# A change to a kernel

A Trainium2 kernel in raw Bass. Each change is traced through the code before it is run; then its result is given, and at the end why.

## The inputs

From the reference program:

~~~python
kernel_name = 'mk_xattn_seq_d4_seqx_r8_858b66'
~~~

The reference program's inputs, by name, type and shape:

~~~text
x: float32 [1, 1024, 128]
ctx_1024: float32 [1, 6404, 128]
mask_1x1xSxS_bk0: bool [1, 1, 1024, 1024]
L0_xattn_attn_norm_w: float32 [128]
L0_xattn_to_qkv_w: float32 [128, 3072]
L0_xattn_to_out_w: float32 [1024, 128]
L0_xattn_persist_mem: float32 [16, 16, 64]
L0_xattn_mem_pool_norm_w: float32 [128]
L0_xattn_to_mem_tokens_w: float32 [128, 128]
L0_xattn_ff_norm_w: float32 [128]
L0_xattn_ff_w1: float32 [128, 682]
L0_xattn_ff_b1: float32 [682]
L0_xattn_ff_w2: float32 [341, 128]
L0_xattn_ff_b2: float32 [128]
L1_xattn_Wq: float32 [128, 128]
L1_xattn_bq: float32 [128]
L1_xattn_Wk: float32 [128, 128]
L1_xattn_bk: float32 [128]
L1_xattn_Wv: float32 [128, 128]
L1_xattn_bv: float32 [128]
L1_xattn_Wo: float32 [128, 128]
L1_xattn_bo: float32 [128]
L1_xattn_W1: float32 [128, 512]
L1_xattn_b1: float32 [512]
L1_xattn_W2: float32 [512, 128]
L1_xattn_b2: float32 [128]
L2_xattn_Wq: float32 [128, 128]
L2_xattn_Wk: float32 [128, 128]
L2_xattn_Wv: float32 [128, 128]
L2_xattn_Wo: float32 [128, 128]
L2_xattn_bo: float32 [128]
L2_xattn_ln_gamma: float32 [128]
L2_xattn_ln_beta: float32 [128]
L3_xattn_sa_wq: float32 [128, 128]
L3_xattn_sa_bq: float32 [128]
L3_xattn_sa_wk: float32 [128, 128]
L3_xattn_sa_bk: float32 [128]
L3_xattn_sa_wv: float32 [128, 128]
L3_xattn_sa_bv: float32 [128]
L3_xattn_sa_wo: float32 [128, 128]
L3_xattn_sa_bo: float32 [128]
L3_xattn_ca_wq: float32 [128, 128]
L3_xattn_ca_bq: float32 [128]
L3_xattn_ca_wk: float32 [128, 128]
L3_xattn_ca_bk: float32 [128]
L3_xattn_ca_wv: float32 [128, 128]
L3_xattn_ca_bv: float32 [128]
L3_xattn_ca_wo: float32 [128, 128]
L3_xattn_ca_bo: float32 [128]
L3_xattn_ff_w1: float32 [128, 512]
L3_xattn_ff_b1: float32 [512]
L3_xattn_ff_w2: float32 [512, 128]
L3_xattn_ff_b2: float32 [128]
L3_xattn_ln1_g: float32 [128]
L3_xattn_ln1_b: float32 [128]
L3_xattn_ln2_g: float32 [128]
L3_xattn_ln2_b: float32 [128]
L3_xattn_ln3_g: float32 [128]
L3_xattn_ln3_b: float32 [128]
~~~

## The kernel

This version passes the check below. Parts that the changes do not touch are left out, as marked.

~~~python
from contextlib import ExitStack
import numpy as np
import concourse.bass as bass
from concourse import mybir
F32 = mybir.dt.float32
BF16 = mybir.dt.bfloat16
U8 = mybir.dt.uint8
ACT = mybir.ActivationFunctionType
ALU = mybir.AluOpType
AX = mybir.AxisListType
P = 128
N = 1024
C = 128
H = 16
HD = C // H
M = 6404
# ... lines 17 to 19 left out
LAST_KEYS = M - (NTILE - 1) * P
# ... lines 21 to 27 left out
QT = N // P
HALF = 512
KRING = 3
KEY_DMAS = 16 * NPART
WV = HD + 1
# ... lines 33 to 44 left out
QBLOCK = 256
LAG = 2
BIG = 1.0e30
PAIR_OF_ONES = float(np.uint32(0x3F803F80).view(np.float32))
SCALE = 1.0 / np.sqrt(np.float32(HD))
DH = 64
SEG = 64
NEX = 32
WK = SEG + NEX
# ... lines 54 to 60 left out
VECS = ["L0_xattn_attn_norm_w", "L0_xattn_mem_pool_norm_w", "L0_xattn_ff_norm_w", "L0_xattn_ff_b2",
# ... lines 62 to 72 left out
        self.ctx = ctx
# ... lines 74 to 87 left out
def scope_tools(k, ctx):
    nc = k.nc
    def sb(text, shape, dt=F32):
        return ctx.enter_context(nc.sbuf_tensor(k.name(text), shape, dt))
    def ps(text, shape):
        return ctx.enter_context(nc.psum_tensor(k.name(text), shape, F32))
    def sem(text):
        k.phase_sems.append(ctx.enter_context(nc.semaphore(k.name(text))))
        return k.phase_sems[-1]
    return sb, ps, sem
def open_phase(k, ctx):
    used, k.phase_sems = k.phase_sems, []
    def clear():
        with k.nc.Block() as block:
            @block.gpsimd
            def _(pool):
                for s in used:
                    pool.sem_clear(s)
    ctx.push(lambda failed, *_: None if failed else clear())
    return ctx.enter_context(k.nc.Block())
def linear(k, pieces, evacuate, on="vector", beside=None, beside_vector=None):
    nc = k.nc
    with ExitStack() as ctx:
        sb, ps, sem = scope_tools(k, ctx)
        banks = [ps("product", [P, HALF]) for _ in range(4)]
# ... lines 113 to 115 left out
        block = ctx.enter_context(nc.Block())
        @block.tensor
        def _(pe):
            for n, (rows, cols, pairs) in enumerate(pieces):
                if n >= 4:
                    pe.wait_ge(bank_free, base + n - 3)
                for i, (w, a) in enumerate(pairs):
                    mm = pe.matmul(banks[n % 4][0:rows, 0:cols], w, a, start=(i == 0), stop=(i == len(pairs) - 1))
                mm.then_inc(product_ready, 1)
# ... lines 125 to 130 left out
            def _(dve):
                beside_vector(dve)
        if beside is not None:
            @block.gpsimd
            def _(pool):
                beside(pool)
        if on == "vector":
            @block.vector
            def _(dve):
                take(dve)
        else:
            @block.scalar
            def _(act):
                take(act)
def steps(k, on, fns):
    nc = k.nc
    with ExitStack() as ctx:
        _, _, sem = scope_tools(k, ctx)
# ... lines 149 to 151 left out
        block = ctx.enter_context(nc.Block())
# ... lines 153 to 159 left out
            def _(dve):
                chain(dve)
        else:
            @block.scalar
            def _(act):
                chain(act)
def halves(out_rows, w, a):
    return [(out_rows, HALF, [(w, a[:, c * HALF:(c + 1) * HALF])]) for c in range(2)]
def cols(a, n, w=HALF):
    return a[:, n * w:(n + 1) * w]
def rms_norm(k, x, w, out, squares, root, n=N):
    nc = k.nc
    width = min(n, HALF)
    parts = range(n // width)
    with ExitStack() as ctx:
        _, ps, sem = scope_tools(k, ctx)
        bank = [ps("mean", [P, HALF]) for _ in parts]
        squared = sem("squared")
        mean_ready = sem("mean_ready")
        root_ready = sem("root_ready")
        inverted = sem("inverted")
        block = open_phase(k, ctx)
        @block.tensor
        def _(pe):
            for c in parts:
                pe.wait_ge(squared, c + 1)
                pe.matmul(bank[c][:, 0:width], k.mean_w[:], cols(squares, c, width), start=True, stop=True)\
                  .then_inc(mean_ready, 1)
        @block.scalar
        def _(act):
            for c in parts:
                act.activation(cols(squares, c, width), cols(x, c, width), ACT.Square).then_inc(squared, 1)
            for c in parts:
                act.wait_ge(mean_ready, c + 1)
                act.activation(cols(root, c, width), bank[c][:, 0:width], ACT.Sqrt, bias=k.eps[:, 0:1])\
                   .then_inc(root_ready, 1)
        @block.vector
        def _(dve):
            for c in parts:
                dve.wait_ge(root_ready, c + 1)
                dve.reciprocal(cols(root, c, width), cols(root, c, width)).then_inc(inverted, 1)
# ... lines 201 to 206 stand in the diff
        sb, ps, sem = scope_tools(k, ctx)
# ... lines 208 to 219 stand in the diff
            @block.gpsimd
            def _(pool):
                beside(pool)
        @block.tensor
        def _(pe):
            for c in range(2):
# ... lines 226 to 233 stand in the diff
                act.wait_ge(centred_ready, c + 1)
# ... lines 235 to 241 stand in the diff
        @block.vector
        def _(dve):
            for c in range(2):
                dve.wait_ge(mean_ready, c + 1)
# ... lines 246 to 255 stand in the diff
    k.x = sb("x", [P, N])
    k.ctx_t = sb("context", [P, M])
    k.vecs = sb("vectors", [P, len(VECS)])
    k.squares = sb("squares", [P, len(SQUARES), P])
    k.mean_w = sb("mean_w", [P, P])
    k.ident = sb("ident", [P, P])
    k.ident_b = sb("ident_b", [P, P], BF16)
    k.eps = sb("eps", [P, 2])
    k.queries = sb("queries", [P, H * N], BF16)
    k.v = {n: k.vecs[:, i:i + 1] for i, n in enumerate(VECS)}
    k.w = {n: k.squares[:, i, :] for i, n in enumerate(SQUARES)}
    k.last_bias = sb("last_bias", [P, 3])
    with ExitStack() as ctx:
        _, _, sem = scope_tools(k, ctx)
        loaded = [sem("loaded") for _ in range(3)]
        constant = sem("constant")
        block = open_phase(k, ctx)
        @block.sync
        def _(sp):
            for i, (dst, src) in enumerate([(k.x[:], d["x_t"]), (k.vecs[:], d["vecs"]), (k.ident[:], d["ident"])]):
                sp.dma_start(dst, src).then_inc(loaded[i], 16)
            for s in loaded:
                sp.wait_ge(s, 16)
        @block.vector
        def _(dve):
            dve.memset(k.mean_w[:], 1.0 / C)
            dve.memset(k.eps[:, 0:1], RMS_EPS)
            dve.memset(k.eps[:, 1:2], LN_EPS)
            dve.wait_ge(loaded[2], 16)
            dve.tensor_copy(k.ident_b[:], k.ident[:]).then_inc(constant, 1)
            dve.wait_ge(constant, 1)
def start_loads(k, named):
    with ExitStack() as ctx:
        for name, _, _ in named:
            k.arrived[name] = k.ctx.enter_context(k.nc.semaphore(k.name("arrived_" + name)))
        block = ctx.enter_context(k.nc.Block())
        @block.sync
        def _(sp):
            for name, dst, src in named:
                sp.dma_start(dst, src).then_inc(k.arrived[name], 16)
def await_loads(k, *names):
    with ExitStack() as ctx:
        block = ctx.enter_context(k.nc.Block())
        @block.sync
        def _(sp):
            for name in names:
                sp.wait_ge(k.arrived[name], 16)
def windowed_layer(k, d, k_parts):
    sb, _, _ = scope_tools(k, k.ctx)
    ff0 = {"w_o": sb("w_o", [P, H, C]), "w1": sb("w1", [P, 2 * DFF]), "w2": sb("w2", [P, 3, C]), "b1": sb("b1", [P, 6])}
    qp = k.queries[:].bitcast(F32).rearrange("p (h n) -> p h n", n=N)
    with ExitStack() as lctx:
        sb, _, _ = scope_tools(k, lctx)
# ... lines 309 to 315 left out
    k.key_ring = scope_tools(k, k.ctx)[0]("key_ring", [P, KRING * M], BF16)
# ... lines 317 to 326 left out
def load_first_keys(k, layer, base, k_parts):
    with ExitStack() as ctx:
        block = ctx.enter_context(k.nc.Block())
        @block.sync
        def _(sp):
            for h in range(2):
                load_keys(k, sp, h, base, k_parts, k.first_keys[layer])
def windowed_projections(k, d, ff0, mask, qp, kp, kx, vs, vx, k_parts):
    nc = k.nc
    with ExitStack() as lctx:
        sb, _, _ = scope_tools(k, lctx)
# ... lines 338 to 341 left out
        xn = sb("x_normed", [P, N])
        t1 = sb("t1", [P, N])
        t2 = sb("t2", [P, N])
        pool = sb("pooled", [P, 4])
        mem_tok = sb("mem_token", [P, NEX])
        start_loads(k, [
            ("w_qkv", w_qkv[:], d["w_qkv"]), ("w_swap", w_swap[:], d["w_swap"]), ("cos", cos[:], d["cos"]),
            ("sin", sin[:], d["sin"]), ("context", k.ctx_t[:], d["ctx_t"]),
            ("squares", k.squares[:], d["squares"].rearrange("w p n -> p w n")),
            ("mask", mask[:], d["window_mask"]), ("persist_k", kx[:, :, 16:NEX], d["persist_k"]),
            ("persist_v", vx[:], d["persist_v"]),
            ("w_o_even", ff0["w_o"][0:DH], d["w_out0"].rearrange("(h r) n -> r h n", r=DH)),
            ("w_o_odd", ff0["w_o"][DH:P], d["w_out0"].rearrange("(h r) n -> r h n", r=DH)),
# ... lines 355 to 361 stand in the diff
        wv = w_qkv[:, 2 * H * DH:3 * H * DH]
        project_values_and_keys(k, xn, wv, vs, k.w["L1_xattn_Wk"], k.v["L1_xattn_bk"], k_parts,
                                beside_vector=lambda dve: dve.reduce_sum(pool[:, 0:1], k.ctx_t[:, 0:M], AX.X))
        steps(k, "vector", [lambda e: e.tensor_scalar(pool[:, 1:2], pool[:, 0:1], 1.0 / M, None, ALU.mult)])
        rms_norm(k, pool[:, 1:2], k.v["L0_xattn_mem_pool_norm_w"], pool[:, 0:1], pool[:, 2:3], pool[:, 3:4], n=1)
        linear(k, [(P, 1, [(k.w["L0_xattn_to_mem_tokens_w"], pool[:, 0:1])])],
               lambda e, n, b: e.tensor_copy(mem_tok[:, 0:16], b.to_broadcast([P, 16])),
               beside=lambda g: g.memset(mem_tok[:, 16:NEX], 0.0))
        linear(k, [(P, 16, [(w_qkv[:, H * DH + P * p:H * DH + P * (p + 1)], mem_tok[:, 0:16])])
                   for p in range(NPAIR)],
               lambda e, n, b: e.tensor_copy(kx[:, n, 0:16], b))
        project_extra_values(k, mem_tok, wv, vx)
def chunk_width(c):
# ... lines 375 to 379 left out
def project_values_and_keys(k, xn, wv, vs, wk, bk, k_parts, beside_vector):
    nc = k.nc
    with ExitStack() as ctx:
        sb, ps, sem = scope_tools(k, ctx)
        bank = [ps("v_product", [P, HALF]) for _ in range(4)]
        kbank = [ps("k_product", [P, CHUNK]) for _ in range(4)]
# ... lines 386 to 395 left out
        block = open_phase(k, ctx)
        @block.tensor
        def _(pe):
            def values(g):
                if g >= 4:
                    pe.wait_ge(copied, g - 3)
                for half in range(2):
                    mm = pe.matmul(bank[g % 4][DH * half:DH * (half + 1), :], xn[:, SEG * g:SEG * (g + 1)],
                                   wv[:, HALF * half:HALF * (half + 1)], start=True, stop=True)
                mm.then_inc(projected, 1)
# ... lines 406 to 415 left out
        def _(act):
            def middle_part(c):
                act.wait_ge(rest_ready, c + 1)
                w = chunk_width(c)
                act.activation(part[:, 1, c % 3, 0:w], rest[:, c % 3, 0:w], ACT.Copy).then_inc(middle, 1)
            for g in range(NSEG):
                if g < NCHUNK:
                    act.wait_ge(k_product, g + 1)
                    if g >= 3:
                        act.wait_ge(stored[g % 3], 16 * NPART * (g // 3))
                    w = chunk_width(g)
                    act.activation(part[:, 0, g % 3, 0:w], kbank[g % 4][:, 0:w], ACT.Identity, bias=bk).then_inc(high, 1)
                act.wait_ge(projected, g + 1)
                act.activation(vs[:, g, :], bank[g % 4][:], ACT.Copy).then_inc(copied, 1)
                if g < NCHUNK:
                    middle_part(g)
# ... lines 432 to 450 left out
        def _(sp):
            for c in range(NCHUNK):
                sp.wait_ge(high, c + 1)
                sp.wait_ge(middle, c + 1)
                sp.wait_ge(low, c + 1)
                store_key_terms(sp, k_parts, part, c, c % 3, stored[c % 3])
            for b in range(3):
                sp.wait_ge(stored[b], 16 * NPART * len(range(b, NCHUNK, 3)))
def project_extra_values(k, mem_tok, wv, vx):
    nc = k.nc
    with ExitStack() as ctx:
        _, ps, sem = scope_tools(k, ctx)
        bank = ps("v_extra_product", [P, HALF])
        projected = sem("projected")
        block = open_phase(k, ctx)
        @block.tensor
        def _(pe):
            for half in range(2):
                mm = pe.matmul(bank[DH * half + NEX:DH * (half + 1), :], mem_tok[:], wv[:, HALF * half:HALF * (half + 1)],
                               start=True, stop=True)
            mm.then_inc(projected, 1)
        @block.vector
        def _(dve):
            dve.wait_ge(projected, 1)
            for half in range(2):
                rows = slice(DH * half + NEX, DH * (half + 1))
                dve.tensor_tensor(vx[rows, :], bank[rows, :], vx[rows, :], ALU.add)
def project_rotary(k, w_qkv, w_swap, xn, cos, sin, qp, kp):
    nc = k.nc
    jobs = [(kind, p, c) for p in range(H // 2) for kind in range(2) for c in range(2)]
    with ExitStack() as ctx:
        sb, ps, sem = scope_tools(k, ctx)
        plain = [ps("plain", [P, HALF]) for _ in range(2)]
        swapped = [ps("swapped", [P, HALF]) for _ in range(2)]
# ... lines 485 to 489 left out
        block = open_phase(k, ctx)
        @block.tensor
        def _(pe):
            for n, (kind, p, c) in enumerate(jobs):
                if n >= 2:
                    pe.wait_ge(turned, 2 * (n - 1))
                o = kind * H * DH + P * p
                pe.matmul(plain[n % 2][:], w_qkv[:, o:o + P], cols(xn, c), start=True, stop=True)
                pe.matmul(swapped[n % 2][:], w_swap[:, o:o + P], cols(xn, c), start=True, stop=True)\
                    .then_inc(projected, 1)
        @block.vector
        def _(dve):
            for n, (kind, p, c) in enumerate(jobs):
                dve.wait_ge(projected, n + 1)
                if n >= 2:
                    dve.wait_ge(summed, n - 1)
                dve.tensor_tensor(by_cos[:, n % 2, :], plain[n % 2][:], cols(cos, c), ALU.mult).then_inc(turned, 1)
                dve.tensor_tensor(by_sin[:, n % 2, :], swapped[n % 2][:], cols(sin, c), ALU.mult).then_inc(turned, 1)
        @block.gpsimd
        def _(pool):
            for n, (kind, p, c) in enumerate(jobs):
                pool.wait_ge(turned, 2 * (n + 1))
                if kind == 0:
                    out, parts = cols(qp[:, p, :], c), (by_cos[:, n % 2, :], by_sin[:, n % 2, :])
                else:
                    out, parts = cols(kp[:, p, :], c), (by_cos[:, n % 2, :], by_sin[:, n % 2, :])
                pool.tensor_tensor(out, parts[0], parts[1], ALU.add).then_inc(summed, 1)
def windowed_attention(k, qp, kp, kx, vs, vx, mask):
    nc = k.nc
    with ExitStack() as ctx:
        sb, ps, sem = scope_tools(k, ctx)
        score = [ps("score", [P, QT, P]) for _ in range(2)]
        pt_own = ps("pt_own", [P, HALF])
        pt_ext = ps("pt_extra", [P, HALF])
        o_bank = [ps("o", [P, HALF]) for _ in range(2)]
        pr = sb("probs", [P, 2, 2, QT, WK])
        pn = sb("probs_normed", [P, 2, QT, 2, P])
        nmax = sb("neg_max", [P, 2, 2, QT])
        tot = sb("total", [P, 2, 2, QT])
        inv = sb("inverse", [P, 2, 2, QT])
# ... lines 530 to 543 left out
        block = open_phase(k, ctx)
# ... lines 545 to 548 left out
        def normalise(eng, p, x):
            own_cols, ext_cols = slice(DH * x, DH * (x + 1)), slice(DH * x + NEX, DH * (x + 1))
            factor = inv[:, p % 2, x, :].unsqueeze(2)
            eng.tensor_tensor(pn[:, p % 2, :, 0, own_cols], pr[:, p % 2, x, :, 0:SEG],
                              factor.to_broadcast([P, QT, SEG]), ALU.mult)
            return eng.tensor_tensor(pn[:, p % 2, :, 1, ext_cols], pr[:, p % 2, x, :, SEG:WK],
                                     factor.to_broadcast([P, QT, NEX]), ALU.mult)
        @block.tensor
        def _(pe):
            def scores(p, c):
                if p >= 1 and c == 0:
                    pe.wait_ge(masked_ready, 2 * p)
                for t in range(4 * c, 4 * (c + 1)):
# ... lines 562 to 566 left out
                    for x in range(2):
                        mm = pe.matmul(score[x][:, t, SEG:WK], qp[head(x), p, P * t:P * (t + 1)], kx[head(x), p, :],
                                       start=True, stop=True)
                if c == 1:
                    mm.then_inc(scores_ready, 1)
            def turn(p, c):
# ... lines 573 to 577 left out
                for t in range(4):
                    pe.transpose(pt_own[:, P * t:P * (t + 1)], pn[:, p % 2, 4 * c + t, 0, :], k.ident[:])
                    mm = pe.transpose(pt_ext[:, P * t:P * (t + 1)], pn[:, p % 2, 4 * c + t, 1, :], k.ident[:])
                mm.then_inc(turned, 1)
            def values(p, c):
# ... lines 583 to 595 left out
                for par in range(2):
                    for x in range(2):
                        rows = extra(x)
                        mm = pe.matmul(o_bank[x][SEG * par:SEG * (par + 1), 4 * SEG * c:4 * SEG * (c + 1)],
# ... lines 600 to 602 left out
                mm.then_inc(o_ready, 1)
# ... lines 604 to 616 left out
        def _(dve):
            m3 = mask[:].unsqueeze(1).to_broadcast([P, QT, WK])
            def mask_and_maximum(p):
# ... lines 620 to 623 left out
                for x in range(2):
                    dve.scalar_tensor_tensor(out=pr[:, p % 2, x, :, :], in0=score[x][:, :, 0:WK], scalar=float(DH) ** -0.5,
                                             in1=m3, op0=ALU.mult, op1=ALU.add).then_inc(masked_ready, 1)
# ... lines 627 to 630 left out
            def normalise_pair(p):
                for x in range(2):
                    dve.wait_ge(exp_ready, QT * (2 * p + x + 1))
                    if x == 1 and p >= 2:
                        dve.wait_ge(probs_odd, p - 1)
                    dve.reciprocal(inv[:, p % 2, x, :], tot[:, p % 2, x, :]).then_inc(inv_ready, 1)
# ... lines 637 to 655 left out
        def _(pool):
            pool.memset(pn[:], 0.0).then_inc(cleared, 1)
            pool.wait_ge(cleared, 1)
            for p in range(NPAIR):
                pool.wait_ge(inv_ready, 2 * (p + 1))
                if p >= 2:
                    pool.wait_ge(turned, 2 * (p - 1))
                normalise(pool, p, 1).then_inc(probs_odd, 1)
        @block.scalar
        def _(act):
            def exps(p, x):
# ... lines 667 to 669 left out
                for t in range(QT):
                    act.activation(pr[:, p % 2, x, t, :], pr[:, p % 2, x, t, :], ACT.Exp, bias=nmax[:, p % 2, x, t:t + 1],
# ... lines 672 to 688 left out
def project_windowed(k, w_o, o_pairs, k_parts, ones_row):
    nc = k.nc
    with ExitStack() as ctx:
        _, ps, sem = scope_tools(k, ctx)
        bank = [ps("o_product", [P, HALF]) for _ in range(2)]
        projected = sem("projected")
        filled = sem("filled")
        block = open_phase(k, ctx)
        @block.gpsimd
        def _(pool):
            for half in range(2):
                pool.memset(k.key_ring[64 * half + 32:64 * half + 64, 0:KRING * N].bitcast(F32), PAIR_OF_ONES)\
                    .then_inc(filled, 1)
        @block.sync
        def _(sp):
            sp.wait_ge(filled, 2)
            for half in range(2):
                row = 64 * half + KROWS
                sp.dma_start(k.key_ring[row:row + 1, :].bitcast(F32), ones_row).then_inc(k.first_keys[0], 16)
            for h in range(2):
                load_keys(k, sp, h, 0, k_parts, k.first_keys[0])
        @block.tensor
        def _(pe):
            for h in range(H):
                for par in range(2):
                    rows = slice(SEG * par, SEG * (par + 1))
                    mm = pe.matmul(bank[par][:], w_o[rows, h, :], o_pairs[rows, h // 2, HALF * (h % 2):HALF * (h % 2 + 1)],
                                   start=(h == 0), stop=(h == H - 1))
            mm.then_inc(projected, 1)
        @block.vector
        def _(dve):
            x4 = k.x[:].rearrange("p (t s n) -> p t s n", s=2, n=SEG)
            dve.wait_ge(projected, 1)
            for par in range(2):
                dve.tensor_tensor(x4[:, :, par, :], bank[par][:].rearrange("p (t n) -> p t n", n=SEG), x4[:, :, par, :],
                                  ALU.add)
def gated_ffn(k, ff0, o_pairs, k_parts, ones_row):
    nc = k.nc
    with ExitStack() as lctx:
        sb, _, _ = scope_tools(k, lctx)
        w_o, w1, w2, b1 = (ff0[n] for n in ("w_o", "w1", "w2", "b1"))
        t1, t2, xn = sb("t1", [P, N]), sb("t2", [P, N]), sb("x_normed", [P, N])
        gate = sb("gate", [P, 3, N])
# ... lines 732 to 738 stand in the diff
               lambda e, n, b: e.activation(gate[0:b.shape[0], jobs[n][0], HALF * jobs[n][1]:HALF * (jobs[n][1] + 1)],
                                            b, ACT.Silu, bias=b1[0:b.shape[0], 3 + jobs[n][0]:4 + jobs[n][0]]),
               on="scalar")
        linear(k, [(FFT[g][1], HALF, [(w1[:, FFT[g][0]:FFT[g][0] + FFT[g][1]], cols(xn, c))]) for g, c in jobs],
               lambda e, n, b: e.scalar_tensor_tensor(
                   out=gated[0:b.shape[0], jobs[n][0], HALF * jobs[n][1]:HALF * (jobs[n][1] + 1)], in0=b,
                   scalar=b1[0:b.shape[0], jobs[n][0]:jobs[n][0] + 1],
                   in1=gate[0:b.shape[0], jobs[n][0], HALF * jobs[n][1]:HALF * (jobs[n][1] + 1)],
                   op0=ALU.add, op1=ALU.mult))
        linear(k, [(P, HALF, [(w2[0:FFT[g][1], g, :], gated[0:FFT[g][1], g, HALF * c:HALF * (c + 1)]) for g in range(3)])
                   for c in range(2)],
               lambda e, n, b: e.scalar_tensor_tensor(out=cols(k.x, n), in0=b, scalar=k.v["L0_xattn_ff_b2"],
                                                      in1=cols(k.x, n), op0=ALU.add, op1=ALU.add))
def query_terms(k, src, w, bias, q_rows, rows_of, rest_fetched, whole=False):
    nc = k.nc
    with ExitStack() as ctx:
        sb, ps, sem = scope_tools(k, ctx)
        bank = [ps("q_product", [P, HALF]) for _ in range(2)]
# ... lines 757 to 760 left out
        scaled = sem("scaled")
# ... lines 762 to 767 left out
        block = open_phase(k, ctx)
        @block.tensor
        def _(pe):
            for c in range(2):
                pe.matmul(bank[c][:], w, cols(src, c), start=True, stop=True).then_inc(projected, 1)
        @block.scalar
        def _(act):
            for c in range(2):
                act.wait_ge(scaled, c + 1)
                act.activation(cols(part[0], c), cols(qf, c), ACT.Copy).then_inc(high, 1)
            for c in range(2):
                act.wait_ge(rest_ready, c + 1)
                act.activation(cols(part[1], c), cols(rest, c), ACT.Copy).then_inc(middle, 1)
            for p, ready in enumerate((high, middle, low)):
                act.wait_ge(ready, 2)
                store_query_rows(act, q_rows, part, p, 1, stored)
        @block.vector
        def _(dve):
            for c in range(2):
                dve.wait_ge(projected, c + 1)
                if bias is None:
                    dve.tensor_scalar(cols(qf, c), bank[c][:], float(SCALE), None, ALU.mult).then_inc(scaled, 1)
                else:
                    dve.tensor_scalar(cols(qf, c), bank[c][:], bias, float(SCALE), ALU.add, ALU.mult)\
                       .then_inc(scaled, 1)
            for c in range(2):
                dve.wait_ge(high, c + 1)
                dve.tensor_tensor(cols(rest, c), cols(qf, c), cols(part[0], c), ALU.subtract).then_inc(rest_ready, 1)
            for c in range(2):
                dve.wait_ge(middle, c + 1)
                dve.tensor_tensor(cols(part[2], c), cols(rest, c), cols(part[1], c), ALU.subtract).then_inc(low, 1)
# ... lines 799 to 823 left out
def key_value_terms(k, src, tk, ni, wk, bk, wv, bv_row, k_parts, vb):
    nc = k.nc
    cw = TPI * tk
    with ExitStack() as ctx:
        sb, ps, sem = scope_tools(k, ctx)
        kps = [ps("k_product", [P, HALF]) for _ in range(2)]
        vps = [ps("v_product", [P, HALF]) for _ in range(2)]
# ... lines 831 to 835 left out
        vbias = sb("v_bias", [P, TPI, C])
# ... lines 837 to 851 left out
        block = open_phase(k, ctx)
# ... lines 853 to 858 left out
        def _(sp):
            if bv_row is not None:
                for t in range(TPI):
                    sp.dma_start(vbias[:, t, :], bv_row.partition_broadcast(P)).then_inc(bias_loaded, 16)
            for c in range(ni):
                for t in range(NPART):
                    sp.wait_ge((k_high, k_mid, k_low)[t], c + 1)
                    if c >= 1:
                        sp.wait_ge(stored[t], 16 * c)
                    sp.dma_start(kd[t][:, :, cw * c:cw * (c + 1)], kpart[:, t, c % 2, 0:cw])\
                      .then_inc(stored[t], 16)
            for t in range(NPART):
                sp.wait_ge(stored[t], 16 * ni)
            sp.wait_ge(k.self_rows, 64)
        @block.tensor
        def _(pe):
            for c in range(ni):
                if c >= 2:
                    pe.wait_ge(k_out, c - 1)
                    pe.wait_ge(v_out, c - 1)
                pe.matmul(kps[c % 2][:, 0:cw], wk, src[:, cw * c:cw * (c + 1)], start=True, stop=True)\
                  .then_inc(k_product, 1)
                for t in range(TPI):
                    o = cw * c + tk * t
                    mm = pe.matmul(vps[c % 2][0:tk, C * t:C * (t + 1)], src[:, o:o + tk], wv, start=True, stop=True)
                mm.then_inc(v_product, 1)
        @block.scalar
        def _(act):
# ... lines 887 to 889 left out
            for c in range(ni):
# ... lines 891 to 896 left out
                else:
                    act.activation(kf[:, b, 0:cw], kps[b][:, 0:cw], ACT.Identity, bias=bk).then_inc(k_out, 1)
# ... lines 899 to 934 left out
        def _(pool):
            def low_values(c):
                pool.wait_ge(v_mid, c + 1)
                pool.tensor_tensor(v_slot(c, 2 * HD + 1), split4(vr[0:tk, c % 2, :]), v_slot(c, HD + 1), ALU.subtract)\
                    .then_inc(v_low, 1)
            for c in range(ni):
                b = c % 2
                pool.wait_ge(v_high, c + 1)
                if c >= 2:
                    pool.wait_ge(v_low, c - 1)
                pool.tensor_tensor(split4(vr[0:tk, b, :]), split4(vf[0:tk, b, :]), v_slot(c, 0), ALU.subtract)\
                    .then_inc(v_rest, 1)
                if c >= 1:
                    low_values(c - 1)
            low_values(ni - 1)
# ... lines 950 to 953 left out
def self_attention(k, tk, ni, kb, qb, vb, k_parts, o_raw, mask, mask_bytes, any_key, next_k_parts):
# ... lines 955 to 957 left out
    with ExitStack() as ctx:
        sb, ps, sem = scope_tools(k, ctx)
        sc_bank = [ps("scores", [P, HALF]) for _ in range(2)]
        mx_bank = [ps("max_scores", [P, 2, HALF]) for _ in range(2)]
        acc = ps("values_sum", [P, HALF])
        small = ps("small", [P, HALF])
        pr = sb("probs", [P, 2 * TPI, HALF])
        pr_low = sb("probs_low", [P, 2 * TPI, HALF], BF16)
        mx = sb("chunk_max", [P, 2 * ni * QT])
        nmax = sb("neg_max", [P, QT], BF16)
# ... lines 968 to 979 left out
        block = open_phase(k, ctx)
# ... lines 981 to 1021 left out
        def _(pe):
            def max_chunk(h, i, n0, units):
                kof = pe.snap((h % KRING) * nk + i * cw)
                qof = pe.snap(h * N)
                for u in units:
# ... lines 1027 to 1029 left out
                    for v in range(2):
                        t = 2 * u + v
                        out = mx_bank[u % 2][:, v, 0:cw]
                        mm = pe.matmul(out, qb[:, bass.ds(qof + t * P, P)], kb[:, bass.ds(kof, cw)],
                                       start=True, stop=False)
                        mm = pe.matmul(out, k.ident_b[:], mask[0][:, bass.ds(i * cw + t * nk, cw)],
                                       start=False, stop=True)
                    mm.then_inc(max_scores, 1)
            def values(tile, slot, first_tile=False, last_tile=False):
# ... lines 1039 to 1042 left out
                for t in range(QT):
# ... lines 1044 to 1048 left out
                    mm = pe.matmul(out, pr_low[0:tk, half, a:a + P], v, start=False, stop=last_tile,
                                   skip_group_check=True)
                mm.then_inc(tile_used, 1)
            def turn_max(h, part):
# ... lines 1053 to 1055 left out
                for t in range(4):
                    mm = pe.matmul(small[0:1, P * t:P * (t + 1)], nmax[:, 4 * part + t:4 * part + t + 1], k.ident_b[:],
                                   start=True, stop=True)
                mm.then_inc(max_turned, 1)
            def body(h, i, first, last, ahead):
# ... lines 1061 to 1065 left out
                for j in range(TPI):
                    for c in range(2):
# ... lines 1068 to 1070 left out
                        mm = pe.matmul(sc_bank[c][0:tk, :], kb[:, bass.ds(kof + j * tk, tk)],
                                       qb[:, bass.ds(qof + c * HALF, HALF)], start=True, stop=False)
                        mm = pe.matmul(sc_bank[c][0:tk, :], k.ident_b[:],
                                       mask[1][:, bass.ds((i * TPI + j) * N + c * HALF, HALF)],
                                       start=False, stop=True)
                        mm.then_inc(scores_ready, 1)
# ... lines 1077 to 1124 left out
        def _(pool):
            def body(h, i, first, last, ahead):
                g = h * ni + i
                g = g if isinstance(g, int) else pool.snap(g)
                mine = HALF if ahead else HALF // 2
                for j in range(TPI):
                    pool.wait_ge(exp_ready, 2 * TPI * g + 2 * j + 1)
                    pool.tensor_tensor(pr_low[0:tk, 2 * j, 0:mine], pr[0:tk, 2 * j, 0:mine], high(2 * j, 0, mine),
                                       ALU.subtract).then_inc(low_pool, 1)
            run(pool, body)
        @block.vector
        def _(dve):
            def take_max(n, slot, i, u):
                dve.wait_ge(max_scores, n + 1)
                dve.tensor_reduce(mx[:, bass.ds(slot * (ni * QT) + i * QT + 2 * u, 2)], mx_bank[u % 2][:, :, 0:cw],
                                  AX.X, ALU.max).then_inc(max_taken, 1)
            def head_maximum(h, taken):
# ... lines 1142 to 1145 left out
                dve.tensor_reduce(nmax[:], mx[:, bass.ds(slot * (ni * QT), ni * QT)].rearrange("p (i t) -> p t i", t=QT),
                                  AX.X, ALU.max, negate=True).then_inc(head_max, 1)
            def take_acc(h):
                dve.wait_ge(tile_used, (h + 1) * (TPI * ni))
                copy = dve.tensor_copy(o_raw[:, bass.ds(h * (QT * VC), QT * VC)], acc[:, 0:QT * VC])
# ... lines 1151 to 1184 left out
def normalised_output(k, o_raw, out_t, any_key):
    nc = k.nc
    with ExitStack() as lctx:
        sb, _, _ = scope_tools(k, lctx)
        o = sb("o", [P, H, QT, HD])
        oq = sb("o_query_major", [P, QT, C])
        inv = sb("inverse", [P, H, QT])
        v = o_raw[:].rearrange("p (h t c) -> p h t c", h=H, t=QT)
        total = v[:, :, :, HD]
        seen = any_key[:].unsqueeze(1).to_broadcast([P, H, QT])
        steps(k, "vector", [
            lambda e: e.tensor_tensor(total, total, seen, ALU.mult),
            lambda e: e.reciprocal(inv[:], total),
            lambda e: e.tensor_tensor(inv[:], inv[:], seen, ALU.mult),
            lambda e: e.tensor_tensor(o[:], v[:, :, :, HD + 1:2 * HD + 1], v[:, :, :, 2 * HD + 1:VC], ALU.add),
            lambda e: e.tensor_tensor(o[:], o[:], v[:, :, :, 0:HD], ALU.add),
            lambda e: e.tensor_tensor(oq[:].rearrange("p t (h d) -> p h t d", h=H), o[:],
                                      inv[:].unsqueeze(3).to_broadcast([P, H, QT, HD]), ALU.mult)])
        with ExitStack() as ctx:
            _, ps, sem = scope_tools(k, ctx)
            bank = [ps("turned", [P, HALF]) for _ in range(2)]
            turned = sem("turned")
            copied = sem("copied")
            block = open_phase(k, ctx)
            @block.tensor
            def _(pe):
                for t in range(QT):
                    pe.transpose(bank[t // 4][:, P * (t % 4):P * (t % 4 + 1)], oq[:, t, :], k.ident[:])\
                      .then_inc(turned, 1)
            @block.scalar
            def _(act):
                for c in range(2):
                    act.wait_ge(turned, 4 * (c + 1))
                    act.activation(cols(out_t, c), bank[c][:], ACT.Copy).then_inc(copied, 1)
# ... lines 1219 to 1257 left out
def cross_attention(k, layer, base, qb, vb, k_parts, o_whole, wv, wo, bo, bv, tails_d, early=(), ahead=None, following=None):
    nc = k.nc
    tiles_by = tiles_through()
    with ExitStack() as ctx:
        sb, ps, sem = scope_tools(k, ctx)
        sc = ps("scores", [P, 3, HALF])
        mxb = ps("max_scores", [P, 2, 2, CHUNK])
        acc = ps("values_sum", [P, HALF])
        pr = sb("probs", [P, RING, HALF])
        mx = sb("chunk_max", [P, 2, NCHUNK, 2, QT // 2])
        nmax = sb("neg_max", [P, QT], BF16)
        nrow = sb("neg_max_rows", [QT, P], BF16)
# ... lines 1270 to 1291 left out
        inverted = sem("inverted")
        scaled = sem("scaled")
# ... lines 1294 to 1305 left out
        block = open_phase(k, ctx)
# ... lines 1307 to 1313 left out
        def _(sp):
# ... lines 1315 to 1323 left out
            def fetch_sums(h):
# ... lines 1325 to 1328 left out
                sp.dma_start(totals[rows, :].rearrange("r (b q) -> r b q", b=4),
                             by_block[HD:WV].to_broadcast([HD, 4, QBLOCK])).then_inc(fetched, 16)
# ... lines 1331 to 1360 left out
        def _(pe):
            def max_step(w):
# ... lines 1363 to 1365 left out
                if u is None:
                    pe.wait_ge(head_max, h + 1)
                    pe.matmul(mxb[0:QT, w % 2, 0, 0:P], nmax[:], k.ident_b[:], start=True, stop=True)\
# ... lines 1369 to 1378 left out
                for half in range(2):
                    rows = head_rows(half)
                    mm = pe.matmul(mxb[:, w % 2, half, 0:width], qb[rows, HALF * h + P * j:HALF * h + P * (j + 1)],
                                   keys(rows, h, MAX_CHUNK * c, MAX_CHUNK * c + width), start=True, stop=True)
                mm.then_inc(max_scores, 1)
            def value_projection(c):
                if c >= 3:
                    pe.wait_ge(v_copied, c - 2)
                if c < NCHUNK - 1:
                    for t in range(4):
                        o = CHUNK * c + P * t
                        mm = pe.matmul(sc[:, c % 3, P * t:P * (t + 1)], k.ctx_t[:, o:o + P], wv, start=True, stop=True)
                else:
# ... lines 1392 to 1395 left out
                    for half in range(2):
                        mm = pe.matmul(sc[32 * half:32 * half + LAST_KEYS, c % 3, 2 * P:3 * P], k.ctx_t[:, M - LAST_KEYS:M],
                                       wv, start=True, stop=True)
                mm.then_inc(v_product, 1)
            def score_slot(g):
# ... lines 1401 to 1406 left out
                for half in range(2):
                    rows = score_rows(half)
                    mm = pe.matmul(sc[32 * half:32 * half + LAST_KEYS, g % 3, :], keys(rows, h, M - LAST_KEYS, M),
                                   qb[rows, q], start=True, stop=True)
                return mm
            def score_op(n):
                if n >= 2:
                    pe.wait_ge(exp_ready, n - 1)
                for g in slots_of_op(n):
                    if g % HEAD_SLOTS == 0:
                        pe.wait_ge(rows_loaded, 32 * (g // HEAD_SLOTS + 1))
                    mm = score_slot(g)
                mm.then_inc(scores_ready, 1)
            def values(i):
# ... lines 1421 to 1426 left out
                for b in range(4):
                    rows = slice(32 * (b // 2), 32 * (b // 2) + LAST_KEYS) if tail else slice(0, P)
                    slot = (g if tail else g + b // 2) % RING
                    mm = pe.matmul(acc[32 * b:32 * b + WV, 0:QBLOCK], vb[rows, h, t, :],
                                   pr[rows, slot, QBLOCK * (b % 2):QBLOCK * (b % 2 + 1)],
                                   start=(t == 0), stop=tail, skip_group_check=True)
                mm.then_inc(tile_used, 1)
# ... lines 1434 to 1469 left out
            for b in range(4):
                mm = pe.matmul(mxb[:, 0, b // 2, QBLOCK * (b % 2):QBLOCK * (b % 2 + 1)], tails[:, 1 + b, :], last_out[:],
                               start=False, stop=True, skip_group_check=True)
                if b % 2 == 1:
                    mm.then_inc(out_ready, 1)
# ... lines 1475 to 1507 left out
        def _(pool):
            pool.memset(vb[:, :, :, HD:WV], 1.0).then_inc(v_ones, 1)
        @block.vector
        def _(dve):
            def take_entry(w):
                h, u = max_entry(w)
                dve.wait_ge(max_scores, w + 1)
                if u is None:
                    if h >= 1:
                        dve.wait_ge(rows_loaded, 32 * h)
                    dve.tensor_copy(nrow[:], mxb[0:QT, w % 2, 0, 0:P]).then_inc(max_taken, 1)
# ... lines 1519 to 1558 left out
            for c in range(2):
                dve.reciprocal(cols(totals, c)[heads], cols(totals, c)[heads]).then_inc(inverted, 1)
            for c in range(2):
                dve.wait_ge(inverted, c + 1)
                scale = dve.tensor_tensor(cols(sums, c)[heads], cols(sums, c)[heads], cols(totals, c)[heads], ALU.mult)
                scale.then_inc(normed if bv is None else scaled, 1)
                if bv is not None:
                    dve.wait_ge(scaled, c + 1)
                    dve.tensor_scalar(cols(sums, c)[heads], cols(sums, c)[heads], bv[heads], None, ALU.add).then_inc(normed, 1)
            dve.wait_ge(last_total, 1)
            dve.reciprocal(last_inverse[:], mxb[:, 1, 0, 0:QBLOCK]).then_inc(last_inverted, 1)
            dve.wait_ge(last_inverted, 1)
            scale = dve.tensor_tensor(last_out[:], acc_s[:, (H - 1) % 2, :], last_inverse[:], ALU.mult)
# ... lines 1572 to 1580 left out
def ffn_weights(k, ctx, layer, w1_d, b1_d, w2_d):
    sb, _, _ = scope_tools(k, ctx)
    w1, w2, b1 = sb("w1", [P, FF]), sb("w2", [P, FF // P, C]), sb("b1", [P, FF // P])
    loads = [(layer + "_w1", w1[:], w1_d), (layer + "_w2", w2[:], w2_d.rearrange("(g r) n -> r g n", r=P)),
             (layer + "_b1", b1[:], b1_d)]
    for name, _, _ in loads:
        k.arrived[name] = k.ctx.enter_context(k.nc.semaphore(k.name("arrived_" + name)))
    return (layer, w1, b1, w2), loads
def ffn(k, x_in, weights, b2, gelu):
    layer, w1, b1, w2 = weights
    with ExitStack() as lctx:
        sb, _, _ = scope_tools(k, lctx)
# ... lines 1593 to 1596 left out
        linear(k, [(P, HALF, [(w1[:, P * g:P * (g + 1)], cols(x_in, c))]) for g, c in jobs],
               lambda e, n, b: e.activation(hid[:, jobs[n][0], HALF * jobs[n][1]:HALF * (jobs[n][1] + 1)], b, fn,
                                            bias=b1[:, jobs[n][0]:jobs[n][0] + 1]), on="scalar")
# ... lines 1600 to 1606 left out
def program(nc, d, out):
    with ExitStack() as ctx:
# ... lines 1609 to 1615 left out
        sb, _, _ = scope_tools(k, ctx)
# ... lines 1617 to 1620 left out
        def attend(layer, prefix, src, w, bq, bo, bv, early=(), ahead=None):
            base = 0 if layer == 0 else 1
            with ExitStack() as c2:
                vb = scope_tools(k, c2)[0]("values", [P, H, NTILE, WV])
# ... lines 1625 to 1628 left out
        with ExitStack() as c2:
# ... lines 1630 to 1635 left out
        with ExitStack() as c2:
            s2 = scope_tools(k, c2)[0]
            m_qk = s2("mask_query_key", [P, QT * N], BF16)
            m_kq = s2("mask_key_query", [P, QT * N], BF16)
            any_key = s2("any_key", [P, QT])
            bytes_qk = s2("mask_bytes_query_key", [P, QT, N], U8)
            def turn_mask(m, raw, name):
                def work(pool):
# ... lines 1644 to 1647 left out
                    pool.tensor_scalar(m[:].rearrange("p (t n) -> p t n", t=QT), raw[:], -1.0, BIG, ALU.add, ALU.mult)
                return work
            with ExitStack() as c3:
                s3 = scope_tools(k, c3)[0]
                bytes_kq = s3("mask_bytes_key_query", [P, QT, N], U8)
                t1, t2 = s3("t1", [P, N]), s3("t2", [P, N])
                start_loads(k, [(n, raw[:], d[n].rearrange("(t p) n -> p t n", p=P))
                                for n, raw in (("mask_qk", bytes_qk), ("mask_kq", bytes_kq))])
                layer_norm(k, k.x[:], v["L2_xattn_ln_gamma"], v["L2_xattn_ln_beta"], k.x[:], t1[:], t2[:],
                           beside=turn_mask(m_qk, bytes_qk, "mask_qk"))
                layer_norm(k, k.x[:], v["L3_xattn_ln1_g"], v["L3_xattn_ln1_b"], hn[:], t1[:], t2[:],
                           beside=turn_mask(m_kq, bytes_kq, "mask_kq"))
            vb = s2("values", [P, H, QT, VC], BF16)
            o_raw = s2("o_raw", [P, H * QT * VC])
# ... lines 1662 to 1667 left out
        with ExitStack() as c2:
            s2 = scope_tools(k, c2)[0]
            t1, t2 = s2("t1", [P, N]), s2("t2", [P, N])
            layer_norm(k, k.x[:], v["L3_xattn_ln2_g"], v["L3_xattn_ln2_b"], hn[:], t1[:], t2[:], beside=restore_ones(k))
        with ExitStack() as c2:
# ... lines 1673 to 1676 left out
            t1, t2 = s2("t1", [P, N]), s2("t2", [P, N])
            layer_norm(k, k.x[:], v["L3_xattn_ln3_g"], v["L3_xattn_ln3_b"], hn[:], t1[:], t2[:])
            ffn(k, hn, weights, v["L3_xattn_ff_b2"], gelu=False)
        with ExitStack() as c3:
            _, _, sem = scope_tools(k, c3)
# ... lines 1682 to 1684 left out
            def _(sp):
                sp.dma_start(out, k.x[:]).then_inc(written, 16)
                sp.wait_ge(written, 16)
def host_layout(inp):
    c = np.ascontiguousarray
    ctx = inp["ctx_1024"][0]
# ... lines 1691 to 1754 left out
~~~

## The check

Each version is built for the chip and then run in the instruction-level simulator with its race detector on. The run must end, and the outputs must be finite and agree with the reference within bounds. A version can fail by a data race, a semaphore race, a deadlock, NaN or inf, wrong values, a read of memory that it has not written, or a refusal by the build. The simulator fills memory that was never written with NaN and refuses most reads of bytes that still belong to an earlier tile.

## Change 1, to the kernel above

~~~diff
--- before.py
+++ after.py
@@ -201,6 +201,46 @@
                 dve.wait_ge(inverted, c + 1)
                 dve.scalar_tensor_tensor(out=cols(out, c, width), in0=cols(x, c, width), scalar=w,
                                          in1=cols(root, c, width), op0=ALU.mult, op1=ALU.mult)
+def wide_rms_norm(k, x, w, out, squares, root):
+    nc = k.nc
+    with ExitStack() as ctx:
+        sb, ps, sem = scope_tools(k, ctx)
+        power = [ps("power", [P, HALF]) for _ in range(2)]
+        spread = [ps("spread", [P, HALF]) for _ in range(2)]
+        inverse = sb("inverse", [P, QT])
+        squared = sem("squared")
+        power_ready = sem("power_ready")
+        root_ready = sem("root_ready")
+        inverted = sem("inverted")
+        diagonal = sem("diagonal")
+        inverse_ready = sem("inverse_ready")
+        block = open_phase(k, ctx)
+        @block.tensor
+        def _(pe):
+            for c in range(2):
+                pe.wait_ge(squared, c + 1)
+                narrow_means(k, pe, power, squares, c).then_inc(power_ready, 1)
+            for c in range(2):
+                pe.wait_ge(diagonal, c + 1)
+                pe.matmul(spread[c][:], k.mean_w[:], cols(root, c), start=True, stop=True).then_inc(inverse_ready, 1)
+        @block.scalar
+        def _(act):
+            for c in range(2):
+                act.activation(cols(squares, c), cols(x, c), ACT.Square).then_inc(squared, 1)
+            for c in range(2):
+                act.wait_ge(power_ready, c + 1)
+                act.activation(cols(inverse, c, 4), power[c][:, 0:4], ACT.Sqrt, bias=k.eps[:, 0:1]).then_inc(root_ready, 1)
+        @block.vector
+        def _(dve):
+            for c in range(2):
+                dve.wait_ge(root_ready, c + 1)
+                dve.reciprocal(cols(inverse, c, 4), cols(inverse, c, 4)).then_inc(inverted, 1)
+                dve.wait_ge(inverted, c + 1)
+                spread_on_diagonal(k, dve, root, inverse, c).then_inc(diagonal, 1)
+            for c in range(2):
+                dve.wait_ge(inverse_ready, c + 1)
+                dve.scalar_tensor_tensor(out=cols(out, c), in0=cols(x, c), scalar=w, in1=spread[c][:],
+                                         op0=ALU.mult, op1=ALU.mult)
 def layer_norm(k, x, g, b, out, centred, root, beside=None):
     nc = k.nc
     with ExitStack() as ctx:
@@ -208,12 +248,16 @@
         bank = [ps("mean", [P, HALF]) for _ in range(2)]
         spread = [ps("variance", [P, HALF]) for _ in range(2)]
         squares = sb("squares", [P, N])
+        power = [ps("power", [P, HALF]) for _ in range(2)]
+        inverse = sb("inverse", [P, QT])
         mean_ready = sem("mean_ready")
         centred_ready = sem("centred_ready")
         squared = sem("squared")
         variance_ready = sem("variance_ready")
         root_ready = sem("root_ready")
         inverted = sem("inverted")
+        diagonal = sem("diagonal")
+        inverse_ready = sem("inverse_ready")
         scaled = sem("scaled")
         block = open_phase(k, ctx)
         if beside is not None:
@@ -226,8 +270,10 @@
                 pe.matmul(bank[c][:], k.mean_w[:], cols(x, c), start=True, stop=True).then_inc(mean_ready, 1)
             for c in range(2):
                 pe.wait_ge(squared, c + 1)
-                pe.matmul(spread[c][:], k.mean_w[:], cols(squares, c), start=True, stop=True)\
-                  .then_inc(variance_ready, 1)
+                narrow_means(k, pe, power, squares, c).then_inc(variance_ready, 1)
+            for c in range(2):
+                pe.wait_ge(diagonal, c + 1)
+                pe.matmul(spread[c][:], k.mean_w[:], cols(root, c), start=True, stop=True).then_inc(inverse_ready, 1)
         @block.scalar
         def _(act):
             for c in range(2):
@@ -235,7 +281,7 @@
                 act.activation(cols(squares, c), cols(centred, c), ACT.Square).then_inc(squared, 1)
             for c in range(2):
                 act.wait_ge(variance_ready, c + 1)
-                act.activation(cols(root, c), spread[c][:], ACT.Sqrt, bias=k.eps[:, 1:2]).then_inc(root_ready, 1)
+                act.activation(cols(inverse, c, 4), power[c][:, 0:4], ACT.Sqrt, bias=k.eps[:, 1:2]).then_inc(root_ready, 1)
             for c in range(2):
                 act.wait_ge(scaled, c + 1)
                 act.activation(cols(out, c), cols(centred, c), ACT.Identity, bias=b, scale=g)
@@ -246,10 +292,22 @@
                 dve.tensor_tensor(cols(centred, c), cols(x, c), bank[c][:], ALU.subtract).then_inc(centred_ready, 1)
             for c in range(2):
                 dve.wait_ge(root_ready, c + 1)
-                dve.reciprocal(cols(root, c), cols(root, c)).then_inc(inverted, 1)
+                dve.reciprocal(cols(inverse, c, 4), cols(inverse, c, 4)).then_inc(inverted, 1)
                 dve.wait_ge(inverted, c + 1)
+                spread_on_diagonal(k, dve, root, inverse, c).then_inc(diagonal, 1)
+            for c in range(2):
+                dve.wait_ge(inverse_ready, c + 1)
                 dve.wait_ge(squared, c + 1)
-                dve.tensor_tensor(cols(centred, c), cols(centred, c), cols(root, c), ALU.mult).then_inc(scaled, 1)
+                dve.tensor_tensor(cols(centred, c), cols(centred, c), spread[c][:], ALU.mult).then_inc(scaled, 1)
+def narrow_means(k, pe, power, squares, c):
+    for t in range(4):
+        mm = pe.matmul(power[c][:, t:t + 1], cols(squares, 4 * c + t, P), k.mean_w[:, 0:1], start=True, stop=True)
+    return mm
+def spread_on_diagonal(k, dve, root, inverse, c):
+    return dve.scalar_tensor_tensor(out=cols(root, c).rearrange("p (t q) -> p t q", q=P),
+                                    in0=k.ident[:].unsqueeze(1).to_broadcast([P, 4, P]), scalar=float(C),
+                                    in1=cols(inverse, c, 4).unsqueeze(2).to_broadcast([P, 4, P]),
+                                    op0=ALU.mult, op1=ALU.mult)
 def load_everything(k, d):
     nc = k.nc
     sb, _, _ = scope_tools(k, k.ctx)
@@ -355,7 +413,7 @@
             ("w1", ff0["w1"][:], d["ff_w1_0"]),
             ("w2", ff0["w2"][:], d["ff_w2_0"].rearrange("(g r) n -> r g n", r=P)), ("b1", ff0["b1"][:], d["ff_b1_0"]),
             ("last_bias", k.last_bias[:], d["last_bias"])])
-        rms_norm(k, k.x[:], k.v["L0_xattn_attn_norm_w"], xn[:], t1[:], t2[:])
+        wide_rms_norm(k, k.x[:], k.v["L0_xattn_attn_norm_w"], xn[:], t1[:], t2[:])
         await_loads(k, "w_qkv", "w_swap", "cos", "sin")
         project_rotary(k, w_qkv, w_swap, xn, cos, sin, qp, kp)
         await_loads(k, "context", "squares", "mask", "persist_k", "persist_v")
@@ -732,7 +790,7 @@
         gated = sb("gated", [P, 3, N])
         await_loads(k, "w_o_even", "w_o_odd", "w1", "w2", "b1", "last_bias")
         project_windowed(k, w_o, o_pairs, k_parts, ones_row)
-        rms_norm(k, k.x[:], k.v["L0_xattn_ff_norm_w"], xn[:], t1[:], t2[:])
+        wide_rms_norm(k, k.x[:], k.v["L0_xattn_ff_norm_w"], xn[:], t1[:], t2[:])
         jobs = [(g, c) for g in range(3) for c in range(2)]
         linear(k, [(FFT[g][1], HALF, [(w1[:, DFF + FFT[g][0]:DFF + FFT[g][0] + FFT[g][1]], cols(xn, c))])
                    for g, c in jobs],
~~~

### Trace

**Step 1. The hunks.**
- H1 adds `wide_rms_norm`. It has PSUM `power` x2 and `spread` x2, SBUF `inverse` [P, 8], and semaphores `squared`, `power_ready`, `root_ready`, `inverted`, `diagonal`, `inverse_ready`.
- H2 gives `layer_norm` `power` x2, `inverse`, `diagonal` and `inverse_ready`.
- H3 makes the variance matmul `narrow_means` into `power`, then adds a matmul of `root` into `spread`.
- H4 makes the Sqrt read `power[c][:, 0:4]` and write `inverse`.
- H5 makes the reciprocal act on `inverse`, adds a diagonal write to `root`, and makes the final multiply read `spread[c]`. It also defines the two helpers.
- H6 and H7 switch two calls from `rms_norm` to `wide_rms_norm`.

**Step 2. Algebra of `narrow_means`.** The stationary operand is `cols(squares, 4 * c + t, P)`, and the moving one is `k.mean_w[:, 0:1]`. For c=0, t=0 the slice is columns 0:128; for c=0, t=3 it is 384:512; for c=1, t=3 it is 896:1024, the last 128 of N. The product is `squares.T @ mean_w`. Its shape is [128 tokens, 1], and entry q is the sum over 128 channels divided by 128. It lands in column t of `power[c]`. K=128, M=128 and N=1, fp32 on both sides, output in PSUM. After c=1 the eight columns cover all 1024 tokens.

**Step 3. Do four `start=True` matmuls in one bank spoil each other?** The Trainium skill's PSUM page says that a first matmul clears the written bits of the whole 2 KiB bank, not its data. None of the four accumulates afterwards: each is its own group and writes its own column. Columns 0 to 3 therefore keep their values, and the reader takes exactly `power[c][:, 0:4]`. No unwritten column is read.

**Step 4. Is the increment on only the fourth matmul enough?** `narrow_means` returns the last `mm`, and `.then_inc(power_ready, 1)` sits on it. The tensor engine page states that matmuls start and complete in program order, so the count reaches 1 after columns 0 to 3 of bank 0 and 2 after bank 1. ACT waits `power_ready >= c + 1`. While ACT reads `power[0]`, PE may write `power[1]`, which is a different [P, 512] fp32 tensor and so a different 2 KiB bank. No collision arises there.

**Step 5. Sqrt and reciprocal.** ACT writes `cols(inverse, c, 4)`, columns 0:4 then 4:8 of an eight-column tile. The bias is `k.eps[:, 0:1]` in the RMS form and `k.eps[:, 1:2]` in the layer norm, matching the old choices. The token is now on the partition, but every row of eps holds the same value, set by memset. DVE waits `root_ready >= c + 1`, takes the reciprocal in place, increments `inverted`, and waits for c + 1 before using it. That closes the same-engine read after write. ACT writing columns 4:8 during DVE's work on 0:4 touches other bytes.

**Step 6. Diagonal values.** `spread_on_diagonal` writes `root[p, t, q] = ident[p, q] * 128 * inverse[p, 4c + t]`. All 4x128 columns are written, with zeros off the diagonal. The matmul then gives `out[m, 128t + q] = sum_p (1/128) * ident[p, q] * 128 * inverse[p, t]`, which is `inverse[q, t]`: the factor of token 128t+q of half c, on every channel row. 128 and 1/128 are exact. Could an infinity times zero make a NaN? The mean of squares plus a positive eps keeps the reciprocal finite. Is `ident` ready? `load_everything` loads it and its phase waits for `loaded[i]`, before any norm.

**Step 7. Operand legality.** `root` arrives as `t2[:]`, so slicing then `rearrange("p (t q) -> p t q", q=P)` makes [128, 4, 128]. `ident` is broadcast in the middle with step 0 and `inverse` in the innermost dimension with step 0, as DVE sources only. Both SBUF inputs start at partition 0, so the cross-quadrant hang condition is not met. The output is named once per element. In the final DVE operations only `spread[c]` is in PSUM; the other tensor is `x` or `centred` in SBUF, so the one-PSUM-input limit holds. GpSimd receives no PSUM operand.

**Step 8. `root` and `spread` handoff.** For c=0 DVE increments `diagonal` to 1, and PE reads `root` 0:512. DVE may meanwhile write 512:1024, a disjoint range. PE increments `inverse_ready` to 1, and DVE waits for that before reading `spread[0]`. PE may then write `spread[1]`, another bank. For c=1 all counts reach 2, and none exceeds it.

**Step 9. Can the new waits form a cycle in `layer_norm`?** PE does means 0 and 1, then waits `squared` 1 and 2, which need ACT after `centred_ready`, which needs only the means. PE next waits `diagonal` 1, needing root_ready 1, which needs variance_ready 1, already issued. `diagonal` 2 needs variance_ready 2, also before PE's last loop. DVE's last loop comes after both diagonal writes, so PE is never starved by it. ACT's `scaled` wait comes after both Sqrts. The order is acyclic. The RMS form is the same chain without the means.

**Step 10. Overwriting `centred` and `x`.** DVE writes `centred` after `squared >= c + 1`, so ACT's Square read is finished; that same chain starts from `centred_ready`, so DVE's own earlier write is complete too. ACT writes `out` (= `k.x` in one call) after `scaled`, which follows the mean matmul and the subtraction of that half. In the RMS form `out` is `xn`, separate from `x`, `t1` and `t2`.

**Step 11. Phase semaphores.** All new `sem(...)` calls stand before `open_phase`, which collects `k.phase_sems` and clears them in a later Block after the phase Block exits. The new ones are cleared with the others, and the names are made by `k.name`.

**Step 12. Space.** `layer_norm` now holds 2+2+2 = 6 banks, while `wide_rms_norm` holds 4. `self_attention` shows 2+4+1+1 = 8 banks taken in its own scope, and `linear` takes 4 in `gated_ffn`, so no lasting PSUM tensor is indicated there. SBUF grows by 32 bytes per partition. The total cannot be formed from the printed lines.

**Step 13. Callers.** Both changed calls pass N=1024 arrays with `t1`, `t2` as `squares`, `root`. The pooled call with `n=1` stays on `rms_norm`. The helpers are module-level functions defined before `program` runs.

**Step 14. Weighing.** No fault is found. The riskiest new access is PE's read of `root` written by DVE, closed by `pe.wait_ge(diagonal, c + 1)`; next is the four-column `power` read, closed by the increment on the fourth matmul. What remains is unseen SBUF occupancy, against only 32 bytes of growth. The forecast is a pass.

Verdict before the run: it passes the check (chance of passing: 94 in 100).

### Result

The version passed the check. It also gave the right result on a Trainium2 chip.

## Why change 1 passed

A near version failed with a data race:

~~~text
PsumBankConflict: PSUM bank conflict (core 0): Activation READ(power_48) and the earlier PE WRITE(power_48) both use PSUM bank 0, partitions 0-31, and nothing orders them: the earlier instruction is PE instruction #8 and engine Activation is only synchronized with PE instructions through #4.
Prior Instruction I-140 :  PE Matmult out=[dt.float32@power_48_set+7:[[8, 128], [1, 1]]] in=[dt.float32@mean_w_5_set:[[128, 128], [1, 1]], dt.float32@t1_29_set+896:[[1024, 128], [1, 128]]] start_tensor_calc=True stop_tensor_calc=True tile_size=(128, 128) tile_position=(0, 0)  update:S[power_ready_53]++1
[cut]
~~~

From that version to this one:

~~~diff
--- before.py
+++ after.py
@@ -206,5 +206,5 @@
     with ExitStack() as ctx:
         sb, ps, sem = scope_tools(k, ctx)
-        power = ps("power", [P, QT])
+        power = [ps("power", [P, HALF]) for _ in range(2)]
         spread = [ps("spread", [P, HALF]) for _ in range(2)]
         inverse = sb("inverse", [P, QT])
@@ -230,5 +230,5 @@
             for c in range(2):
                 act.wait_ge(power_ready, c + 1)
-                act.activation(cols(inverse, c, 4), cols(power, c, 4), ACT.Sqrt, bias=k.eps[:, 0:1]).then_inc(root_ready, 1)
+                act.activation(cols(inverse, c, 4), power[c][:, 0:4], ACT.Sqrt, bias=k.eps[:, 0:1]).then_inc(root_ready, 1)
         @block.vector
         def _(dve):
@@ -249,5 +249,5 @@
         spread = [ps("variance", [P, HALF]) for _ in range(2)]
         squares = sb("squares", [P, N])
-        power = ps("power", [P, QT])
+        power = [ps("power", [P, HALF]) for _ in range(2)]
         inverse = sb("inverse", [P, QT])
         mean_ready = sem("mean_ready")
@@ -282,5 +282,5 @@
             for c in range(2):
                 act.wait_ge(variance_ready, c + 1)
-                act.activation(cols(inverse, c, 4), cols(power, c, 4), ACT.Sqrt, bias=k.eps[:, 1:2]).then_inc(root_ready, 1)
+                act.activation(cols(inverse, c, 4), power[c][:, 0:4], ACT.Sqrt, bias=k.eps[:, 1:2]).then_inc(root_ready, 1)
             for c in range(2):
                 act.wait_ge(scaled, c + 1)
@@ -301,6 +301,6 @@
                 dve.tensor_tensor(cols(centred, c), cols(centred, c), spread[c][:], ALU.mult).then_inc(scaled, 1)
 def narrow_means(k, pe, power, squares, c):
-    for t in range(4 * c, 4 * (c + 1)):
-        mm = pe.matmul(power[:, t:t + 1], squares[:, P * t:P * (t + 1)], k.mean_w[:, 0:1], start=True, stop=True)
+    for t in range(4):
+        mm = pe.matmul(power[c][:, t:t + 1], cols(squares, 4 * c + t, P), k.mean_w[:, 0:1], start=True, stop=True)
     return mm
 def spread_on_diagonal(k, dve, root, inverse, c):
~~~

The change could most easily have broken where ACT reads the first half's means while PE writes the second half's. In `wide_rms_norm`, ACT waits only `power_ready >= 1` before its first Sqrt, and nothing makes PE hold the four matmuls of c=1 until that read ends. The line that keeps this right is `power = [ps("power", [P, HALF]) for _ in range(2)]`: 512 fp32 columns are 2 KiB, one whole bank per half, so ACT reads one bank and PE writes another.

The near version had `power = ps("power", [P, QT])`, eight columns in a single bank. Its message names that overlap: an Activation read of `power_48` against a PE write of `power_48_set+7`, PE instruction #8, while ACT is synchronized only through #4. Numbers 1 to 4 are the first half's matmuls and #8 is the last of the second half, with `t1_29_set+896` as its stationary operand. The columns differ, but the bank and partitions are the same.

The rule is in the message and on the Trainium skill's PSUM page: two engines must be ordered by bank and 32-partition quadrant, not by address. The page reports measured hardware errors for such overlaps even at disjoint columns. `layer_norm` received the same pair of banks.

The trace in hindsight. The forecast was right. Step 4 decided it: ACT may read `power[0]` while PE writes `power[1]`, "a different 2 KiB bank". Step 8 makes the same bank argument for `spread`. The SBUF total in step 12 rested on left-out lines; the passing build settles that doubt, and the chip run gave the right result. Step 14 ranks the `root` handoff as riskiest and closes the `power` read by the increment on the fourth matmul. That increment also stood in the near version, which raced; the separate bank of step 4 is what closes the hazard.

To carry over. When a change lets one engine read the first part of a PSUM result while PE writes the next part, check that the parts lie in different banks or quadrants, or that a wait orders them; disjoint columns and a correct count for the first part are not enough.
